# A change to a kernel

A Trainium2 kernel in raw Bass. Each change is traced through the code before it is run; then its result is given, and at the end why.

## The kernel

This version passes the check below. Parts that the changes do not touch are left out, as marked.

~~~python
from contextlib import ExitStack
import concourse.bass as bass
from concourse import mybir
F32 = mybir.dt.float32
F32R = mybir.dt.float32r
BF16 = mybir.dt.bfloat16
FP16 = mybir.dt.float16
I32 = mybir.dt.int32
U32 = mybir.dt.uint32
ALU = mybir.AluOpType
ACT = mybir.ActivationFunctionType
AX_X = mybir.AxisListType.X
P = 128
KIB = 1024
class Chain:
    def __init__(self, eng, sem):
        self.eng, self.sem, self.n = eng, sem, 0
    def __call__(self, ins):
        self.n = self.n + 1
        ins.then_inc(self.sem, 1)
        self.eng.wait_ge(self.sem, self.n)
def gps_layer(nc, x, src, dst, W1, b1, gamma, beta, W2, b2, WqT, bq, WkT, bk, WvT, bv, WoT, bo,
              rwT, w1T, fb1, w2T, fb2, out):
    T, D = x.shape
    NB = -(-T // P)
    TP = NB * P
    LAST = T - (NB - 1) * P
    KC = D // P
    H = 8
    DH = D // H
    NPAIR = H // 2
    TILES = [(c, min(512, TP - c)) for c in range(0, TP, 512)]
    KTILES = [(c, min(512, T - c)) for c in range(0, T, 512)]
    CW = T + 1
    CTILES = [(c, min(512, CW - c)) for c in range(0, CW, 512)]
    NT = len(TILES)
    E = src.shape[0]
    EP = max(p for p in range(1, P + 1) if E % p == 0)
    EC = E // EP
    SC = 4 * P
    NSC = -(-E // SC) + NB
    NSC += NSC % 2
    NCH = 4 * NSC
    NE = rwT.shape[1]
    F = w1T.shape[1]
    FC = F // P
    CAP = 512
    NG = H * NB
    EPS_K, EPS_LN = 1e-6, 1e-5
    q_dram = nc.dram_tensor("q_scratch", [2, D, TP], F32, kind="Internal").ap()
    k_dram = nc.dram_tensor("k_scratch", [2, D, TP], F32, kind="Internal").ap()
    v_dram = nc.dram_tensor("v_scratch", [P, H, NB * P], F32, kind="Internal").ap()
    e_dram = nc.dram_tensor("edge_scratch", [P * NCH, 2], I32, kind="Internal").ap()
    with ExitStack() as ctx:
        def sb(name, shape, dt):
            return ctx.enter_context(nc.sbuf_tensor(name, shape, dt))
        def sem(name):
            return ctx.enter_context(nc.semaphore(name))
        ident = sb("ident", [P, P], F32)
        ones_m = sb("ones_m", [P, P], F32)
        mask_a = sb("mask_a", [P, P], F32)
        mask_b = sb("mask_b", [P, P], F32)
        head_ones = sb("head_ones", [P, P], F32)
        before = sb("before", [P, P], F32)
        iota_f = sb("iota_f", [P, P], F32)
        iota_h = sb("iota_h", [P, TP], FP16)
        ln_mv = sb("ln_mv", [P, NB, 2], F32)
        ln_st = sb("ln_st", [P, NB, 6], F32)
        rstd = sb("rstd", [P, NB], F32)
        nt_a = sb("nt_a", [P, NB], F32)
        nt_i = sb("nt_i", [P, NB], I32)
        rowsum = sb("rowsum", [P, NG], F32)
# ... lines 73 to 75 left out
        deg = sb("deg", [P, NB], F32)
# ... lines 77 to 89 left out
        def at(name, kib, shape, dt):
            return nc.alloc_sbuf_tensor_at(name, shape, dt, offset=arena_base + int(kib * KIB))
        H1 = at("H1", 177, [P, NB, D], F32)
        VV = at("VV", 0, [P, H, NB, P], F32R)
        XT = [at("xt_hi", 40, [P, KC, TP], F32R), at("xt_lo", 60, [P, KC, TP], F32R)]
        WH = [[at(f"w{r}_{'hl'[k]}", 80 + 16 * r + 8 * k, [P, KC, D], F32R) for k in range(2)] for r in range(2)]
        WRAW = [at(f"wraw{r}", 112 + 8 * r, [P, KC, D], F32) for r in range(2)]
        X = at("X", 128, [P, NB, D], F32)
        QF = [at(f"qf{r}", 128 + 15 * r, [P, TP], F32) for r in range(2)]
        QH = [at(f"qh{r}", 133 + 15 * r, [P, TP], F32R) for r in range(2)]
        QL = [at(f"ql{r}", 138 + 15 * r, [P, TP], F32R) for r in range(2)]
# ... lines 101 to 120 left out
        QS = [at(f"qs{r}", 0 + 20 * r, [P, 2, TP], F32R) for r in range(2)]
        KS = [at(f"ks{r}", 10 + 20 * r, [P, TP], F32R) for r in range(2)]
        VS = [at(f"vs{r}", 15 + 20 * r, [P, NB, P], F32R) for r in range(2)]
        PT = [[at(f"pt{r}{'hl'[k]}", 40 + 20 * r + 10 * k, [P, NB, 2 * P], F32R) for k in range(2)] for r in range(2)]
        SN = [at(f"sn{r}", 80 + 5 * r, [P, T], F32) for r in range(2)]
        PR = [at(f"pr{r}", 90 + 5 * r, [P, TP], F32) for r in range(2)]
        OP = at("OP", 100, [P, NPAIR, TP], F32)
        OM = at("OM", 120, [P, NPAIR, TP], F32)
        ON = [at("on_hi", 40, [P, NPAIR, TP], F32R), at("on_lo", 60, [P, NPAIR, TP], F32R)]
        WO = [at("wo_hi", 0, [P, KC, D], F32R), at("wo_lo", 8, [P, KC, D], F32R)]
        WO_RAW = at("wo_raw", 140, [P, KC, D], F32)
# ... lines 132 to 134 left out
        ACC = at("ACC", 157, [P, NB, D], F32)
        CT = at("CT", 105, [P, NB, TP], F32)
        CTR = at("CTR", 105, [P, NB, TP], F32R)
        OHS = [at(f"ohs{r}", 80 + 2.5 * r, [P, TP], BF16) for r in range(8)]
        OHD = [at(f"ohd{r}", 28 + 0.25 * r, [P, P], BF16) for r in range(8)]
        e_load = at("e_load", 24, [P, NCH, 2], I32)
        e_df = at("e_df", 26, [P, NCH], F32)
        oh_dist = [at(f"oh_dist{r}", 16 + 2.5 * r, [P, TP], BF16) for r in range(2)]
        e_sf = at("e_sf", 27, [P, NCH], F32)
        HS = [at("hs_hi", 60, [P, NB, D], F32R), at("hs_lo", 80, [P, NB, D], F32R)]
        G = at("G", 16, [P, KC, TP], F32)
        roots_t = at("roots_t", 100, [1, TP], F32)
        dinv_all = at("dinv_all", 36, [P, TP], F32)
        GR = [at("gr_hi", 177, [P, KC, TP], F32R), at("gr_lo", 16, [P, KC, TP], F32R)]
# ... lines 149 to 153 left out
        XN = [at(f"xn{r}", kib, [P, D], F32) for r, kib in enumerate((36, 38, 3, 5))]
        X2T = [at("x2t_hi", 177, [P, KC, TP], F32R), at("x2t_lo", 40, [P, KC, TP], F32R)]
        RW_RAW = at("rw_raw", 0, [P, KC, NE], F32)
        RW = [at("rw_hi", 1, [P, KC, NE], F32R), at("rw_lo", 2, [P, KC, NE], F32R)]
# ... lines 158 to 162 left out
        LG = at("LG", 100, [P, NB, NE], F32)
        EL = at("EL", 102.5, [P, NB, NE], F32)
        MK = at("MK", 29, [P, NB, NE], F32)
        MR = at("MR", 31.5, [P, NB, NE], F32)
# ... lines 167 to 170 left out
        HF = at("HF", 105, [P, FC, TP], F32)
        HFH = [at("hf_hi", 115, [P, FC, TP], F32R), at("hf_lo", 125, [P, FC, TP], F32R)]
        PS = ctx.enter_context(nc.psum_tensor("PS", [P, 8, 512], F32))
# ... lines 174 to 234 left out
        xr_in = sem("xr_in")
        xr_b = sem("xr_b")
        wo_ps = sem("wo_ps")
        acc_done = sem("acc_done")
        e_ready = sem("e_ready")
        oh_dve = sem("oh_dve")
        oh_dist_done = sem("oh_dist_done")
        oh_act = sem("oh_act")
        ct_ps = sem("ct_ps")
        ct_add = sem("ct_add")
        ct_ready = [sem("ct_ready_even"), sem("ct_ready_odd")]
        dd_ready = sem("dd_ready")
        dr_ps = sem("dr_ps")
        dr_done = sem("dr_done")
        hs_hi = sem("hs_hi")
        hs_lo = sem("hs_lo")
        g_ps = sem("g_ps")
# ... lines 252 to 285 left out
        def blk(b):
            return slice(b * P, (b + 1) * P)
        PARTS = [(0, 4), (4, NB)]
        def pt_banks(b0, b1):
            return ps_flat[:, 3 * 512 + b0 * P:3 * 512 + b1 * P].rearrange("p (b t) -> p b t", b=b1 - b0)
        def row_bcast(v):
            return v.rearrange("(a n) -> a n", a=1).to_broadcast([P, v.shape[0]])
        def w_view(w):
            return w.rearrange("(c p) n -> p c n", p=P)
        @block.sync
        def _(sp):
# ... lines 297 to 316 left out
            def load_head(h, slot):
                rows = bass.ds(h * DH, DH)
                for half in range(2):
                    part = slice(half * DH, (half + 1) * DH)
                    sp.dma_start(QS[slot][part, :, :].bitcast(F32),
                                 q_dram[:, rows, :].rearrange("l d t -> d l t")).then_inc(stack_in[slot], 16)
                    sp.dma_start(KS[slot][part, :].bitcast(F32), k_dram[half, rows, :]).then_inc(stack_in[slot], 16)
                sp.dma_start(VS[slot][:, :, :].bitcast(F32).rearrange("p b d -> p (b d)"),
                             v_dram[:, bass.ds(h, 1), :].rearrange("p a n -> p (a n)")).then_inc(stack_in[slot], 16)
            sp.wait_ge(v_lo, NB)
            sp.dma_start(v_dram, VV[:, :, :, :].bitcast(F32).rearrange("p h b d -> p h (b d)")).then_inc(v_out, 16)
# ... lines 328 to 361 left out
        def _(gp):
            link = Chain(gp, pool)
            nc.gpsimd.memset(X[:, NB - 1, :], 0.0).then_inc(x_pad, 1)
            nc.gpsimd.memset(e_fill[:, :], -1).then_inc(fill_set, 1)
            nc.gpsimd.memset(ones_c[:, :], 1.0)
            nc.gpsimd.memset(ones_m[:, :], 1.0)
# ... lines 368 to 376 left out
            nc.gpsimd.affine_select(out=ident[:, :], in_=ident[:, :], compare_op=ALU.not_equal, fill=1.0,
                                    base=0, pattern=[[-1, P]], channel_multiplier=1)
            nc.gpsimd.affine_select(out=before[:, :], in_=before[:, :], compare_op=ALU.is_gt, fill=0.0,
                                    base=0, pattern=[[1, P]], channel_multiplier=-1)
            nc.gpsimd.iota(iota_f[:, :], pattern=[[1, P]], base=0, channel_multiplier=0,
                           allow_small_or_imprecise_dtypes=True)
            nc.gpsimd.iota(iota_h[:, :], pattern=[[1, TP]], base=0, channel_multiplier=0,
                           allow_small_or_imprecise_dtypes=True).then_inc(const_done, 1)
            gp.wait_ge(fill_out, 64)
            gp.wait_ge(scat_ready, 1)
            for c in range(EC):
                nc.gpsimd.indirect_dma_start(
                    out=e_dram, out_offset=bass.IndirectOffsetOnAxis(ap=pos_i[:, c:c + 1], axis=0),
                    in_=pairs[:, c, :], in_offset=None).then_inc(scat_done, 16)
            gp.wait_ge(edges_placed, 1)
            gp.wait_ge(h1_done, NB)
            gp.wait_ge(ks_ps, 1)
            gp.wait_ge(qk_out[0], 32 * NPAIR)
            gp.wait_ge(qk_out[1], 32 * NPAIR)
            nc.gpsimd.memset(ACC[:, NB - 1, :], 0.0).then_inc(x_pad, 1)
            gp.wait_ge(x_pad, 2)
            gp.dma_start(ACC[:, 0:NB - 1, :], x[0:(NB - 1) * P, :].rearrange("(b p) d -> p b d", p=P)).then_inc(xr_in, 16)
# ... lines 399 to 404 left out
            nc.gpsimd.affine_select(out=head_rows[:, :], in_=head_rows[:, :], compare_op=ALU.is_ge, fill=0.0,
                                    base=DH - 1, pattern=[[-1, D]], channel_multiplier=DH).then_inc(head_rows_done, 1)
            gp.wait_ge(xr_in, 48)
            nc.gpsimd.tensor_tensor(ACC[:, :, :], ACC[:, :, :], bo_all[:, None, :].to_broadcast([P, NB, D]),
                                    ALU.add).then_inc(xr_b, 1)
            for p in range(NPAIR - 1):
                gp.wait_ge(o_out, NB * (p + 1))
                nc.gpsimd.tensor_tensor(OP[:, p, :], OP[:, p, :], OM[:, p, :], ALU.add).then_inc(o_sum, 1)
            gp.wait_ge(wo_lo, 1)
            gp.wait_ge(xr_b, 1)
            nc.gpsimd.memset(CT[:, 7:NB, :], 0.0)
            gp.wait_ge(o_sum, NPAIR)
            nc.gpsimd.memset(CT[:, 3:7, :], 0.0)
            gp.wait_ge(on_lo, NPAIR * NT)
            link(nc.gpsimd.memset(CT[:, 0:3, :], 0.0))
            for b in range(NB):
                nc.gpsimd.tensor_copy(CT[:, b, b * P:(b + 1) * P], ident[:, :]).then_inc(ct_add, 1)
        def one(ap3):
            return ap3.rearrange("p a d -> p (a d)")
        @block.scalar
        def _(act):
            def xt_high(b):
                act.wait_ge(xt_ps, b + 1)
                nc.scalar.activation(XT[0][:, :, bass.ds(b * P, P)],
                                     PS[:, bass.ds(b % 2, 1), :].rearrange("p a (c t) -> p (a c) t", c=KC),
                                     ACT.Copy).then_inc(xt_hi, 1)
            def v_high(b):
                act.wait_ge(v_biased, b + 1)
                nc.scalar.activation(VV[:, :, bass.ds(b, 1), 0:DH].rearrange("p h a d -> p (h a) d"),
                                     vt[:, bass.ds(b % 2, 1), :].rearrange("p a (h d) -> p (a h) d", h=H),
                                     ACT.Copy).then_inc(v_hi, 1)
            xt_high(0)
            xt_high(1)
            for n in range(2):
                act.wait_ge(w_in[n], 16)
                nc.scalar.activation(WH[n][0][:, :, :], WRAW[n][:, :, :], ACT.Copy).then_inc(w_hi, 1)
            with act.Fori(0, NB - 2) as b:
                v_high(b)
# ... lines 443 to 445 left out
            for n in range(2):
                act.wait_ge(w_in[n + 2], 16)
                act.wait_ge((v_ps, h1_ps)[n], NB)
                nc.scalar.activation(WH[n][0][:, :, :], WRAW[n][:, :, :], ACT.Copy).then_inc(w_hi, 1)
            act.wait_ge(bias_in, 16 * 7)
            act.wait_ge(xn_ready, NB)
            act.wait_ge(xt_ps, NB)
            for j in range(2 * NPAIR):
# ... lines 454 to 459 left out
                for t, (c0, w) in enumerate(TILES):
# ... lines 461 to 463 left out
                    nc.scalar.activation(QH[j % 2][:, c0:c0 + w], PS[:, n % 4, 0:w], ACT.Relu,
                                         bias=bias).then_inc(qk_act, 1)
            def exp_step(p, i):
                g = p * (2 * NB) + i
                act.wait_ge(s_neg, g + 1)
                if not (first(p) and i < 2):
                    act.wait_ge(pt_ps, g * 2 - 2)
                nc.scalar.activation(PR[i % 2][:, 0:T], SN[i % 2][:, :], ACT.Exp, scale=-1.0,
                                     bias=negmax[:, i % 2:i % 2 + 1],
                                     accum_out=rowsum[:, bass.ds(g, 1)]).then_inc(p_exp, 1)
            def hi_step(p, i):
                g = p * (2 * NB) + i
                if i % 2 == 0 and not (first(p) and i < 4):
                    act.wait_ge(av_done, p * NB + i // 2 - 1)
                for part, (b0, b1) in enumerate(PARTS):
                    act.wait_ge(pt_ps, g * 2 + (part + 1))
                    nc.scalar.activation(PT[i // 2 % 2][0][:, b0:b1, (i % 2) * P:(i % 2 + 1) * P], pt_banks(b0, b1),
                                         ACT.Copy).then_inc(pt_hi, 1)
            def out_step(p, k):
                a, m = ((OP, OM) if k < NB // 2 else (OM, OP))
                cols = slice((k % (NB // 2)) * 2 * P, (k % (NB // 2) + 1) * 2 * P)
                act.wait_ge(av_done, p * NB + k + 1)
                keep, move = ((slice(0, DH), slice(DH, P)) if k < NB // 2 else (slice(DH, P), slice(0, DH)))
                nc.scalar.activation(one(OP[keep, bass.ds(p, 1), cols]), PS[keep, 6 + k % 2, 0:2 * P], ACT.Copy)
                nc.scalar.activation(one(OM[keep, bass.ds(p, 1), cols]), PS[move, 6 + k % 2, 0:2 * P],
                                     ACT.Copy).then_inc(o_out, 1)
            def first(p):
                return type(p) is int and p == 0
# ... lines 492 to 512 left out
            act.wait_ge(wo_in, 16)
            nc.scalar.activation(WO[0][:, :, :], WO_RAW[:, :, :], ACT.Copy).then_inc(wo_hi, 1)
            act.wait_ge(rt_ps, 1)
            nc.scalar.activation(sums_t[:, :], ps_flat[0:H, 3 * 512:3 * 512 + TP], ACT.Copy).then_inc(rt_done, 1)
            act.wait_ge(av_done, NG // 2)
            for t, (c0, w) in enumerate(TILES):
                for p in range(NPAIR):
                    act.wait_ge(on_f, NPAIR * t + p + 1)
                    nc.scalar.activation(ON[0][:, p, c0:c0 + w], OP[:, p, c0:c0 + w], ACT.Copy).then_inc(on_hi, 1)
            def one_hot(i, par, wait=True):
                nc.scalar.activation(oh_dist[par][:, 0:T], iota_h[:, 0:T], ACT.Abs, scale=-1.0,
                                     bias=e_sf[:, bass.ds(i * 4 + 3, 1)]).then_inc(oh_dist_done, 1)
                act.wait_ge(oh_dist_done, i + 1)
                if wait:
                    act.wait_ge(ct_ps, i - 1)
                nc.scalar.activation(OHS[4 * par + 3][:, 0:T], oh_dist[par][:, 0:T], ACT.Relu, scale=-1.0,
                                     bias=ones_m[:, 0:1]).then_inc(oh_act, 1)
            act.wait_ge(e_ready, 1)
            one_hot(0, 0, wait=False)
            one_hot(1, 1, wait=False)
            act.wait_ge(w2_in, 32)
            nc.scalar.activation(W2H[0][:, :, :], W2_RAW[:, :, :], ACT.Copy).then_inc(w2_hi, 1)
            with act.Fori(1, NSC // 2) as k:
                one_hot(k * 2, 0)
                one_hot(k * 2 + 1, 1)
            act.wait_ge(ct_add, NB + NSC)
            act.wait_ge(dd_ready, 1)
            for b in range(NB):
                if b % 2 == 0:
                    nc.scalar.activation(CTR[:, b, :], CT[:, b, :], ACT.Copy).then_inc(ct_ready[0], 1)
                nc.scalar.activation(HS[0][:, b, :], H1[:, b, :], ACT.Copy, scale=dinv[:, b:b + 1]).then_inc(hs_hi, 1)
                if b == 0:
                    act.wait_ge(rt_ps, 2)
                    nc.scalar.activation(roots_t[:, :], ps_flat[0:1, 5 * 512:5 * 512 + TP], ACT.Copy).then_inc(rt_done, 1)
                if 2 <= b < 2 + NT:
                    c0, w = TILES[b - 2]
                    act.wait_ge(dr_ps, b - 1)
                    nc.scalar.activation(dinv_all[:, c0:c0 + w], PS[:, 6 + (b - 2) % 2, 0:w], ACT.Copy).then_inc(dr_done, 1)
            act.wait_ge(hs_lo, NB)
            for c in range(KC):
                act.wait_ge(bn_done, max(c, 1))
                scale, bias = small[:, c:c + 1], small[:, KC + c:KC + c + 1]
                nc.scalar.activation(GR[0][:, c, :], G[:, c, :], ACT.Relu, scale=scale, bias=bias)
                nc.scalar.activation(G[:, c, :], G[:, c, :], ACT.Relu, scale=scale, bias=bias).then_inc(gr_relu, 1)
            act.wait_ge(g_ps, KC * NT)
            with act.Fori(0, NB) as b:
                act.wait_ge(h2_b, b + 1)
                nc.scalar.activation(one(H2[0][:, bass.ds(b, 1), :]), one(ht[:, bass.ds(b % 2, 1), :]), ACT.Copy,
                                     scale=dinv[:, bass.ds(b, 1)]).then_inc(h2_hi, 1)
            act.wait_ge(f_in, 64)
            for raw, hi in ((RW_RAW, RW[0]), (F1_RAW, F1[0]), (F2_RAW, F2[0])):
                nc.scalar.activation(hi[:, :, :], raw[:, :, :], ACT.Copy).then_inc(f_hi, 1)
            def x2t_high(b):
                act.wait_ge(x2t_ps, b + 1)
                nc.scalar.activation(X2T[0][:, :, blk(b)], PS[:, 2 + b % 2, :].rearrange("p (c t) -> p c t", c=KC),
                                     ACT.Copy).then_inc(x2t_hi, 1)
            def gelu(t, f):
                n, (c0, w) = FC * t + f, TILES[t]
                act.wait_ge(u_ps, n + 1)
                nc.scalar.activation(HF[:, f, c0:c0 + w], PS[:, (6, 7, 0)[n % 3], 0:w], ACT.Gelu,
                                     bias=fb1_sb[:, f:f + 1]).then_inc(u_gelu, 1)
                act.wait_ge(u_gelu, n + 1)
                nc.scalar.activation(HFH[0][:, f, c0:c0 + w], HF[:, f, c0:c0 + w], ACT.Copy).then_inc(u_hi, 1)
            for b in range(8):
                x2t_high(b)
# ... lines 578 to 590 left out
        def _(ve):
            V = nc.vector
            link = Chain(ve, dve)
            def rsqrt(out_t, in_t, n):
                t, ti = nt_a[:, 0:n], nt_i[:, 0:n]
                link(V.tensor_scalar(ti, in_t.bitcast(I32), 1, None, ALU.logical_shift_right))
                link(V.tensor_scalar(out_t.bitcast(I32), ti, float(-0x5F3759DF), -1.0, ALU.add, ALU.mult))
                for _ in range(3):
                    link(V.scalar_tensor_tensor(t, out_t, -0.5, out_t, ALU.mult, ALU.mult))
                    link(V.tensor_tensor(t, t, in_t, ALU.mult))
                    link(V.scalar_tensor_tensor(out_t, t, 1.5, out_t, ALU.add, ALU.mult))
# ... lines 602 to 615 left out
            def layernorm_1(b0, b1):
                layernorm(b0, b1, lambda b: X[:, b, :], lambda b: X[:, b, :], lambda b: None,
                          lambda b: ve.wait_ge(x_in[b], 16), xn_ready)
            layernorm_1(0, 2)
            layernorm_1(2, 6)
            def weight_low(n):
                ve.wait_ge(w_hi, n + 1)
                V.tensor_tensor(WH[n % 2][1][:, :, :], WRAW[n % 2][:, :, :], WH[n % 2][0][:, :, :].bitcast(F32),
                                ALU.subtract).then_inc(w_lo, 1)
            def xt_low(b):
                ve.wait_ge(xt_hi, b + 1)
                V.tensor_tensor(XT[1][:, :, bass.ds(b * P, P)],
                                PS[:, bass.ds(b % 2, 1), :].rearrange("p a (c t) -> p (a c) t", c=KC),
                                XT[0][:, :, bass.ds(b * P, P)].bitcast(F32), ALU.subtract).then_inc(xt_lo, 1)
            def v_bias(b):
                ve.wait_ge(v_ps, b + 1)
                V.tensor_tensor(one(vt[:, bass.ds(b % 2, 1), :]), one(PS[:, bass.ds(b % 2 + 2, 1), :]), bv_all[:, :],
                                ALU.add).then_inc(v_biased, 1)
            def h1_bias(b):
                ve.wait_ge(h1_ps, b + 1)
                V.tensor_tensor(one(H1[:, bass.ds(b, 1), :]), one(PS[:, bass.ds(b % 2 + 4, 1), :]), b1_all[:, :],
                                ALU.add).then_inc(h1_done, 1)
            def v_low(b):
                ve.wait_ge(v_hi, b + 1)
                V.tensor_tensor(VV[:, :, bass.ds(b, 1), DH:P].rearrange("p h a d -> p (h a) d"),
                                vt[:, bass.ds(b % 2, 1), :].rearrange("p a (h d) -> p (a h) d", h=H),
                                VV[:, :, bass.ds(b, 1), 0:DH].rearrange("p h a d -> p (h a) d").bitcast(F32),
                                ALU.subtract).then_inc(v_lo, 1)
# ... lines 644 to 652 left out
            def bucket_total(b):
                V.tensor_scalar(e_mask[:, :], e_bf[:, :], iota_f[0:EP, b:b + 1], None, ALU.is_equal, ALU.add,
                                accum_out=e_tot[0:EP, b:b + 1]).then_inc(etot_ready, 1)
# ... lines 656 to 681 left out
            def edge_offsets():
                ve.wait_ge(epre_ready, 1)
                link(V.tensor_copy(e_cnti[:, :], PS[:, 7, 64:64 + NB]))
                link(V.tensor_scalar(e_cnt[:, :], e_cnti[:, :], float(SC - 1), None, ALU.add))
                link(V.tensor_copy(e_cnti[:, :], e_cnt[:, :]))
                link(V.tensor_scalar(e_cnti[:, :], e_cnti[:, :], 9, None, ALU.logical_shift_right))
                link(V.tensor_copy(e_nsc[:, :], e_cnti[:, :]))
                link(V.tensor_tensor_scan(e_end[:, :], ones_c[:, 0:NB], e_nsc[:, :], 0.0, ALU.mult, ALU.add))
                link(V.tensor_tensor(e_base[:, :], e_end[:, :], e_nsc[:, :], ALU.subtract))
                link(V.tensor_scalar(e_base[:, :], e_base[:, :], float(SC), -1.0, ALU.mult, ALU.add))
                link(V.tensor_tensor(e_base[:, :], PS[:, 7, 0:NB], e_base[:, :], ALU.add))
                link(V.memset(e_pos[:, :], 0.0))
            def edge_bucket(b):
                link(V.tensor_scalar(e_mask[:, :], e_bf[:, :], iota_f[0:EP, b:b + 1], None, ALU.is_equal))
                link(V.tensor_tensor_scan(e_cum[:, :], ones_c[0:EP, 0:EC], e_mask[:, :], 0.0, ALU.mult, ALU.add))
                link(V.scalar_tensor_tensor(e_cum[:, :], e_cum[:, :], e_base[0:EP, b:b + 1], e_mask[:, :],
                                            ALU.add, ALU.mult))
                link(V.tensor_tensor(e_pos[:, :], e_pos[:, :], e_cum[:, :], ALU.add))
            def edge_places():
                link(V.tensor_copy(e_tmp[:, :], e_pos[:, :]))
                link(V.tensor_scalar(pos_i[:, :], e_tmp[:, :], 2, P - 1, ALU.logical_shift_right, ALU.bitwise_and))
                link(V.tensor_scalar(pos_i[:, :], pos_i[:, :], float(NCH), None, ALU.mult))
                link(V.tensor_scalar(e_bkt[:, :], e_tmp[:, :], 9, 2, ALU.logical_shift_right, ALU.logical_shift_left))
                link(V.tensor_tensor(pos_i[:, :], pos_i[:, :], e_bkt[:, :], ALU.add))
                link(V.tensor_scalar(e_tmp[:, :], e_tmp[:, :], 3, None, ALU.bitwise_and))
                link(V.tensor_tensor(pos_i[:, :], pos_i[:, :], e_tmp[:, :], ALU.add))
                link(V.tensor_scalar(pairs[:, :, 0], e_dst[:, :], P - 1, None, ALU.bitwise_and))
                V.tensor_copy(pairs[:, :, 1], e_src[:, :]).then_inc(scat_ready, 1)
            def superchunk_offsets():
                link(V.memset(e_acc[:, :], 0.0))
                for b in range(NB):
                    link(V.scalar_tensor_tensor(e_acc[:, :], iota_f[0:1, 0:NSC], e_end[0:1, b:b + 1], e_acc[:, :],
                                                ALU.is_ge, ALU.add))
                link(V.tensor_scalar(e_acc[:, :], e_acc[:, :], float(NB - 1), float(TP), ALU.min, ALU.mult))
                V.tensor_copy(bkt_row[:, :], e_acc[:, :]).then_inc(edges_placed, 1)
                ve.wait_ge(edges_placed, 1)
            EDGE_J = (NB + 1) // 2
# ... lines 719 to 737 left out
            def first(p):
                return type(p) is int and p == 0
            def neg_step(p, i):
                g = p * (2 * NB) + i
                ve.wait_ge(s_ready, g + 1)
                if not (first(p) and i < 2):
                    ve.wait_ge(p_exp, g - 1)
                V.tensor_scalar(SN[i % 2][:, :], ps_flat[:, 0:T], negr[:, bass.ds(g, 1)], None, ALU.mult, ALU.min,
                                accum_out=negmax[:, i % 2:i % 2 + 1]).then_inc(s_neg, 1)
            def lo_step(p, i):
                g = p * (2 * NB) + i
                q = slice((i % 2) * P, (i % 2 + 1) * P)
                for part, (b0, b1) in enumerate(PARTS):
                    ve.wait_ge(pt_hi, g * 2 + (part + 1))
                    V.tensor_tensor(PT[i // 2 % 2][1][:, b0:b1, q], pt_banks(b0, b1),
                                    PT[i // 2 % 2][0][:, b0:b1, q].bitcast(F32), ALU.subtract).then_inc(pt_lo, 1)
            def att_steps(p):
                for i in range(2 * NB):
                    neg_step(p, i)
                    if i > 0:
                        lo_step(p, i - 1)
                    elif not first(p):
                        lo_step(p - 1, 2 * NB - 1)
# ... lines 761 to 772 left out
            def normalise(t, p):
                n, (c0, w) = NPAIR * t + p, TILES[t]
                ve.wait_ge(r_ps, n + 1)
                V.tensor_tensor(OP[:, p, c0:c0 + w], PS[:, n % 3, 0:w], OP[:, p, c0:c0 + w], ALU.mult).then_inc(on_f, 1)
            def normal_low(t, p):
                n, (c0, w) = NPAIR * t + p, TILES[t]
                ve.wait_ge(on_hi, n + 1)
                V.tensor_tensor(ON[1][:, p, c0:c0 + w], OP[:, p, c0:c0 + w], ON[0][:, p, c0:c0 + w].bitcast(F32),
                                ALU.subtract).then_inc(on_lo, 1)
            steps = [(t, p) for t in range(NT) for p in range(NPAIR)]
            for n, (t, p) in enumerate(steps):
                normalise(t, p)
                if n == 1:
                    ve.wait_ge(wo_hi, 1)
                    V.tensor_tensor(WO[1][:, :, :], WO_RAW[:, :, :], WO[0][:, :, :].bitcast(F32),
                                    ALU.subtract).then_inc(wo_lo, 1)
                if n > 0:
                    normal_low(*steps[n - 1])
            normal_low(*steps[-1])
            ve.wait_ge(edges_back, 16)
            V.tensor_copy(e_df[:, :], e_load[:, :, 0])
            V.tensor_copy(e_sf[:, :], e_load[:, :, 1]).then_inc(e_ready, 1)
            ve.wait_ge(e_ready, 1)
            ve.wait_ge(r_ps, NPAIR * NT)
            for oh in OHS:
                V.memset(oh[:, T:CW], 1.0)
            ct_flat = CT[:, :, :].rearrange("p b t -> p (b t)")
            def one_hots(i, par, wait=True):
                if wait:
                    ve.wait_ge(ct_ps, i - 1)
                for j in range(4):
                    col = bass.ds(i * 4 + j, 1)
                    if j < 3:
                        V.tensor_scalar(OHS[4 * par + j][:, 0:T], iota_h[:, 0:T], e_sf[:, col], None, ALU.is_equal)
                    V.tensor_scalar(OHD[4 * par + j][:, :], iota_h[:, 0:P], e_df[:, col], None,
                                    ALU.is_equal).then_inc(oh_dve, 1)
            def add_counts(i, par):
                off = ve.value_load(bkt_row[0:1, bass.ds(i, 1)], min_val=0, max_val=(NB - 1) * TP)
                ve.wait_ge(ct_ps, i + 1)
                ve.wait_ge(ct_add, i + NB)
                V.tensor_tensor(ct_flat[:, bass.ds(off, CW)], ps_flat[:, par * 2048:par * 2048 + CW],
                                ct_flat[:, bass.ds(off, CW)], ALU.add).then_inc(ct_add, 1)
            one_hots(0, 0, wait=False)
            one_hots(1, 1, wait=False)
            ve.wait_ge(xr_b, 1)
            with ve.Fori(0, NB) as b:
                ve.wait_ge(wo_ps, b + 1)
                V.tensor_tensor(one(ACC[:, bass.ds(b, 1), :]), one(PS[:, bass.ds(b % 4 + 4, 1), :]),
                                one(ACC[:, bass.ds(b, 1), :]), ALU.add).then_inc(acc_done, 1)
            ve.wait_ge(ct_add, NB)
            add_counts(0, 0)
            one_hots(2, 0)
# ... lines 825 to 828 left out
                one_hots(k * 2 + 2, 0)
                add_counts(k * 2 + 1, 1)
            one_hots(NSC - 1, 1)
            add_counts(NSC - 2, 0)
            add_counts(NSC - 1, 1)
            ve.wait_ge(ct_add, NB + NSC)
            link(V.tensor_scalar(deg[:, :], CT[:, :, T], 1.0, None, ALU.add))
            rsqrt(dinv[:, :], deg[:, :], NB)
            V.tensor_copy(deg[:, :], dinv[:, :]).then_inc(dd_ready, 1)
            for b in range(NB):
                if b % 2 == 1:
                    V.tensor_copy(CTR[:, b, :], CT[:, b, :]).then_inc(ct_ready[1], 1)
                ve.wait_ge(hs_hi, b + 1)
                V.scalar_tensor_tensor(HS[1][:, b, :], H1[:, b, :], dinv[:, b:b + 1], HS[0][:, b, :].bitcast(F32),
                                       ALU.mult, ALU.subtract).then_inc(hs_lo, 1)
            ve.wait_ge(w2_hi, 1)
            V.tensor_tensor(W2H[1][:, :, :], W2_RAW[:, :, :], W2H[0][:, :, :].bitcast(F32), ALU.subtract).then_inc(w2_lo, 1)
            ve.wait_ge(dr_done, NT)
            def channel_stats(c):
                for t, (c0, w) in enumerate(TILES):
                    n = NT * c + t
                    ve.wait_ge(g_ps, n + 1)
                    V.tensor_tensor(G[:, c, c0:c0 + w], PS[:, n % 8, 0:w], dinv_all[:, c0:c0 + w],
                                    ALU.mult).then_inc(g_done, 1)
                ve.wait_ge(g_done, NT * (c + 1))
                for t, (c0, w) in enumerate(KTILES):
                    last = V.bn_stats(ln_st[:, t, :], G[:, c, c0:c0 + w])
                link(last)
                link(V.bn_aggr(ln_mv[:, c, :], ln_st[:, 0:NT, :]))
            def batch_norm(c0, c1):
                c, cb = slice(c0, c1), slice(KC + c0, KC + c1)
                link(V.tensor_scalar(var_c[:, c], ln_mv[:, c, 1], EPS_LN, None, ALU.add))
                rsqrt(rstd[:, c], var_c[:, c], c1 - c0)
                link(V.tensor_tensor(small[:, c], gamma_sb[:, c], rstd[:, c], ALU.mult))
                link(V.tensor_tensor(small[:, cb], ln_mv[:, c, 0], small[:, c], ALU.mult))
                V.tensor_tensor(small[:, cb], beta_sb[:, c], small[:, cb], ALU.subtract).then_inc(bn_done, 1)
            def relu_low(c):
                ve.wait_ge(gr_relu, c + 1)
                V.tensor_tensor(GR[1][:, c, :], G[:, c, :], GR[0][:, c, :].bitcast(F32), ALU.subtract).then_inc(gr_lo, 1)
            channel_stats(0)
            channel_stats(1)
# ... lines 870 to 878 left out
            def h2_bias(b):
                ve.wait_ge(h2_ps, b + 1)
                V.tensor_tensor(one(ht[:, bass.ds(b % 2, 1), :]), one(PS[:, bass.ds((b + 4) % 8, 1), :]), b2_all[:, :],
                                ALU.add).then_inc(h2_b, 1)
            def h2_low(b):
                ve.wait_ge(h2_hi, b + 1)
                V.scalar_tensor_tensor(one(H2[1][:, bass.ds(b, 1), :]), one(ht[:, bass.ds(b % 2, 1), :]),
                                       dinv[:, bass.ds(b, 1)], one(H2[0][:, bass.ds(b, 1), :]).bitcast(F32),
                                       ALU.mult, ALU.subtract).then_inc(h2_lo, 1)
            h2_bias(0)
            h2_bias(1)
# ... lines 890 to 898 left out
            def x2_add(b):
                ve.wait_ge(a2_ps, b + 1)
                V.scalar_tensor_tensor(ACC[:, b, :], PS[:, (6, 7, 0, 1)[b % 4], :], dinv[:, b:b + 1], ACC[:, b, :],
                                       ALU.mult, ALU.add).then_inc(x2_done, 1)
            def x2t_low(b):
                ve.wait_ge(x2t_hi, b + 1)
                V.tensor_tensor(X2T[1][:, :, blk(b)], PS[:, 2 + b % 2, :].rearrange("p (c t) -> p c t", c=KC),
                                X2T[0][:, :, blk(b)].bitcast(F32), ALU.subtract).then_inc(x2t_lo, 1)
            def layernorm_2(b0, b1):
                layernorm(b0, b1, lambda b: ACC[:, b, :], lambda b: XN[b % 4][:, :],
                          lambda b: ve.wait_ge(x2t_ps, b - 3) if b >= 4 else None,
                          lambda b: ve.wait_ge(x2_done, b + 1), xn2_ready)
            def hidden_low(t):
                c0, w = TILES[t]
                for f in range(FC):
                    ve.wait_ge(u_hi, FC * t + f + 1)
                    V.tensor_tensor(HFH[1][:, f, c0:c0 + w], HF[:, f, c0:c0 + w], HFH[0][:, f, c0:c0 + w].bitcast(F32),
                                    ALU.subtract).then_inc(u_lo, 1)
# ... lines 917 to 977 left out
        def _(pe):
            MM = nc.tensor.matmul
            def product(out_t, pairs_t):
                steps = [(a[i], b[j]) for a, b in pairs_t for i, j in ((0, 0), (0, 1), (1, 0))]
                for s, (l, r) in enumerate(steps):
                    last = MM(out_t, l, r, start=s == 0, stop=s == len(steps) - 1)
                return last
            pe.wait_ge(const_done, 1)
            def transpose_x(b):
                pe.wait_ge(xn_ready, b + 1)
                if b >= 2:
                    pe.wait_ge(xt_lo, b - 1)
                for c in range(KC):
                    last = nc.tensor.transpose(PS[:, b % 2, c * P:(c + 1) * P], X[:, b, c * P:(c + 1) * P], ident[:, :])
                last.then_inc(xt_ps, 1)
# ... lines 993 to 1011 left out
            def key_sums(j):
                pe.wait_ge(qk_act, NT * (j + 1))
                for b in range(NB):
                    g = 2 * NB * (j - NPAIR) + b
                    last = MM(PS[:, 6, g:g + NB + 1:NB], QF[j % 2][:, blk(b)], head_ones[:, DH - 1:DH + 1],
                              start=True, stop=True)
                if j == 2 * NPAIR - 1:
                    last.then_inc(ks_ps, 1)
                else:
                    last.then_inc(ks_read, 1)
# ... lines 1022 to 1035 left out
            def first(p):
                return type(p) is int and p == 0
            def scores(p, i):
                s = i // NB
                if i % NB == 0:
                    pe.wait_ge(stack_in[s], (p + 1) * 80)
                if not (first(p) and i == 0):
                    pe.wait_ge(s_neg, p * (2 * NB) + i)
                for part in range(2):
                    for t, (c0, w) in enumerate(KTILES):
                        last = MM(PS[:, t, 0:w], QS[s][:, part, blk(i % NB)], KS[s][:, c0:c0 + w],
                                  start=part == 0, stop=part == 1)
                last.then_inc(s_ready, 1)
            def transposes(p, i):
                g = p * (2 * NB) + i
                pe.wait_ge(p_exp, g + 1)
                for part, (b0, b1) in enumerate(PARTS):
                    if not (first(p) and i == 0):
                        pe.wait_ge(pt_lo, g * 2 - (1 - part))
                    for b in range(b0, b1):
                        last = nc.tensor.transpose(PS[:, 3 + b // 4, b % 4 * P:(b % 4 + 1) * P], PR[i % 2][:, blk(b)],
                                                   ident[:, :])
                    last.then_inc(pt_ps, 1)
            def values(p, k, half):
                if half == 0:
                    pe.wait_ge(pt_lo, p * (4 * NB) + 4 * (k + 1))
                    if not (first(p) and k < 2):
                        pe.wait_ge(o_out, p * NB + k - 1)
                for b in range(half * NB // 2, (half + 1) * NB // 2):
                    for part in range(2):
                        last = MM(PS[:, 6 + k % 2, 0:2 * P], VS[k // (NB // 2)][:, b, :], PT[k % 2][part][:, b, :],
                                  start=b == 0 and part == 0, stop=b == NB - 1 and part == 1)
                if half == 1:
                    last.then_inc(av_done, 1)
            def att_steps(p):
                for i in range(2 * NB):
                    scores(p, i)
                    if i > 0:
                        transposes(p, i - 1)
                    elif not first(p):
                        transposes(p - 1, 2 * NB - 1)
                    k, half = ((i - 3) // 2, 0) if i % 2 else ((i - 4) // 2, 1)
                    if k >= 0:
                        values(p, k, half)
                    elif not first(p):
                        values(p - 1, k + NB, half)
# ... lines 1082 to 1094 left out
            def spread_sums(t):
                c0, w = TILES[t]
                for p in range(NPAIR):
                    n = NPAIR * t + p
                    if n >= 3:
                        pe.wait_ge(on_f, n - 2)
                    MM(PS[:, n % 3, 0:w], head_rows[0:H, blk(p)], sums_t[:, c0:c0 + w], start=True, stop=True).then_inc(r_ps, 1)
            def project(t):
                pe.wait_ge(on_lo, NPAIR * (t + 1))
                for b in range(TILES[t][0] // P, (TILES[t][0] + TILES[t][1]) // P):
                    if b >= 4:
                        pe.wait_ge(acc_done, b - 3)
                    product(PS[:, 4 + b % 4, :], [([ON[l][:, c, blk(b)] for l in range(2)],
                                                   [WO[l][:, c, :] for l in range(2)]) for c in range(KC)]).then_inc(wo_ps, 1)
# ... lines 1109 to 1116 left out
            project(1)
            project(2)
            def counts(i, par, wait=True):
                if wait:
                    pe.wait_ge(ct_add, i + NB - 1)
                for j in range(4):
                    if j < 3:
                        pe.wait_ge(oh_dve, i * 4 + (j + 1))
                    else:
                        pe.wait_ge(oh_dve, i * 4 + 4)
                        pe.wait_ge(oh_act, i + 1)
                    for t, (c0, w) in enumerate(CTILES):
                        last = MM(PS[:, 4 * par + t, 0:w], OHD[4 * par + j][:, :], OHS[4 * par + j][:, c0:c0 + w],
                                  start=j == 0, stop=j == 3)
                last.then_inc(ct_ps, 1)
            pe.wait_ge(acc_done, NB)
            pe.wait_ge(on_f, NPAIR * NT)
            with pe.Fori(0, NSC // 2) as k:
                counts(k * 2, 0)
                counts(k * 2 + 1, 1)
            pe.wait_ge(ct_add, NB + NSC)
            pe.wait_ge(dd_ready, 1)
            for b in range(NB):
# ... lines 1140 to 1142 left out
            def spread_roots(t):
                c0, w = TILES[t]
                MM(PS[:, 6 + t % 2, 0:w], ones_m[0:1, :], roots_t[:, c0:c0 + w], start=True, stop=True).then_inc(dr_ps, 1)
            def agg1(n, b):
                c, (c0, w) = n // NT, TILES[n % NT]
                for l in range(2):
                    last = MM(PS[:, n % 8, 0:w], HS[l][:, b, c * P:(c + 1) * P], CTR[:, b, c0:c0 + w],
                              start=b == 0 and l == 0, stop=b == NB - 1 and l == 1)
                if b == NB - 1:
                    last.then_inc(g_ps, 1)
            for b in range(NB):
                pe.wait_ge(ct_ready[b % 2], b // 2 + 1)
                pe.wait_ge(hs_lo, b + 1)
                for n in range(2 * NT):
                    agg1(n, b)
                if b == 0:
                    spread_roots(0)
                    spread_roots(1)
# ... lines 1161 to 1169 left out
            def h2_part(b, c):
                for k, (i, j) in enumerate(((0, 0), (0, 1), (1, 0))):
                    last = MM(PS[:, (b + 4) % 8, :], GR[i][:, c, blk(b)], W2H[j][:, c, :],
                              start=c == 0 and k == 0, stop=c == KC - 1 and k == 2)
                if c == KC - 1:
                    last.then_inc(h2_ps, 1)
# ... lines 1176 to 1188 left out
            def agg2(b):
                if b < 4:
                    pe.wait_ge(h2_b, (3, 4, 5, 6)[b])
                else:
                    pe.wait_ge(x2_done, b - 3)
                for d in range(NB):
                    if b == 0:
                        pe.wait_ge(h2_lo, d + 1)
                    for l in range(2):
                        last = MM(PS[:, A2_BANKS[b % 4], :], CTR[:, d, blk(b)], H2[l][:, d, :],
                                  start=d == 0 and l == 0, stop=d == NB - 1 and l == 1)
                last.then_inc(a2_ps, 1)
            def transpose_x2(b):
                pe.wait_ge(xn2_ready, b + 1)
                if b >= 2:
                    pe.wait_ge(x2t_lo, b - 1)
                for c in range(KC):
                    last = nc.tensor.transpose(PS[:, 2 + b % 2, c * P:(c + 1) * P], XN[b % 4][:, c * P:(c + 1) * P],
                                               ident[:, :])
                last.then_inc(x2t_ps, 1)
            def logits(b):
                pe.wait_ge(x2t_lo, b + 1)
                if b == 0:
                    pe.wait_ge(f_lo, 3)
                product(PS[:, 4 + b // 8, b % 8 * NE:(b % 8 + 1) * NE],
                        [([X2T[l][:, c, blk(b)] for l in range(2)], [RW[l][:, c, :] for l in range(2)])
                         for c in range(KC)]).then_inc(lg_ps, 1)
            U_BANKS = (6, 7, 0)
            def hidden(t, f):
                n, (c0, w) = FC * t + f, TILES[t]
                pe.wait_ge(x2t_lo, (c0 + w) // P)
                if n >= 3:
                    pe.wait_ge(u_gelu, n - 2)
                else:
                    pe.wait_ge(x2_done, NB)
                product(PS[:, U_BANKS[n % 3], 0:w], [([F1[l][:, c, blk(f)] for l in range(2)],
                                                      [X2T[l][:, c, c0:c0 + w] for l in range(2)])
                                                     for c in range(KC)]).then_inc(u_ps, 1)
            def ffn_out(b):
                if b >= 3:
                    pe.wait_ge(y_done, b - 2)
                pe.wait_ge(u_lo, FC * (b // 4 + 1))
                product(PS[:, 1 + b % 3, :], [([HFH[l][:, f, blk(b)] for l in range(2)], [F2[l][:, f, :] for l in range(2)])
                                              for f in range(FC)]).then_inc(y_ps, 1)
# ... lines 1233 to 1273 left out
_TRANSPOSED = {'L0_mix_Wq', 'L0_mix_Wk', 'L0_mix_Wv', 'L0_mix_Wo', 'L0_ffn_router_w', 'L0_ffn_w1', 'L0_ffn_w2'}
_INS = ['x', 'src', 'dst', 'L0_gnn_W1', 'L0_gnn_b1', 'L0_gnn_gamma', 'L0_gnn_beta', 'L0_gnn_W2', 'L0_gnn_b2',
        'L0_mix_Wq', 'L0_mix_bq', 'L0_mix_Wk', 'L0_mix_bk', 'L0_mix_Wv', 'L0_mix_bv', 'L0_mix_Wo', 'L0_mix_bo',
        'L0_ffn_router_w', 'L0_ffn_w1', 'L0_ffn_b1', 'L0_ffn_w2', 'L0_ffn_b2']
def kernel(**inputs):
# ... lines 1279 to 1284 left out
    for name in _INS:
# ... lines 1286 to 1288 left out
        args.append(nc.dram_tensor(f"in_{name}_dram", a.shape, _mybir.dt.from_np(a.dtype), kind="ExternalInput").ap())
    x = inputs['x']
    out = nc.dram_tensor("out_0_dram", x.shape, _mybir.dt.float32, kind="ExternalOutput").ap()
# ... lines 1292 to 1295 left out
~~~

## The check

Each version is built for the chip and then run in the instruction-level simulator with its race detector on. The run must end, and the outputs must be finite and agree with the reference within bounds. A version can fail by a data race, a semaphore race, a deadlock, NaN or inf, wrong values, a read of memory that it has not written, or a refusal by the build. The simulator fills memory that was never written with NaN and refuses most reads of bytes that still belong to an earlier tile. The race detector takes semaphore waits and drains, with what follows from them, as order. Queue order serves between TensorE's matmuls and transposes, except in the row-tile case below; on another engine it does not order a compute instruction's write after an earlier compute instruction's read, whatever the distance. It also counts as data races, when nothing orders them, two engines on one PSUM bank and 32-partition quadrant, reads included; two matmuls from different row tiles of one tiling mode into one bank and quadrant; and two Pool instructions in which different Q7 cores both read or both write the same 16 partitions, the cores being counted from each operand's start partition. A wait on an engine's compute instruction covers its earlier compute instructions. Most reads of SBUF or PSUM bytes last written under another tensor's name are refused, padding included.

## Change 1, to the kernel above

~~~diff
--- before.py
+++ after.py
@@ -63,7 +63,8 @@
         head_ones = sb("head_ones", [P, P], F32)
         before = sb("before", [P, P], F32)
         iota_f = sb("iota_f", [P, P], F32)
-        iota_h = sb("iota_h", [P, TP], FP16)
+        iota_d = sb("iota_d", [P, P], FP16)
+        iota_s = sb("iota_s", [P, TP], FP16)
         ln_mv = sb("ln_mv", [P, NB, 2], F32)
         ln_st = sb("ln_st", [P, NB, 6], F32)
         rstd = sb("rstd", [P, NB], F32)
@@ -139,7 +140,7 @@
         OHD = [at(f"ohd{r}", 28 + 0.25 * r, [P, P], BF16) for r in range(8)]
         e_load = at("e_load", 24, [P, NCH, 2], I32)
         e_df = at("e_df", 26, [P, NCH], F32)
-        oh_dist = [at(f"oh_dist{r}", 16 + 2.5 * r, [P, TP], BF16) for r in range(2)]
+        e_half = at("e_half", 16, [P, NCH], F32)
         e_sf = at("e_sf", 27, [P, NCH], F32)
         HS = [at("hs_hi", 60, [P, NB, D], F32R), at("hs_lo", 80, [P, NB, D], F32R)]
         G = at("G", 16, [P, KC, TP], F32)
@@ -238,11 +239,11 @@
         acc_done = sem("acc_done")
         e_ready = sem("e_ready")
         oh_dve = sem("oh_dve")
-        oh_dist_done = sem("oh_dist_done")
         oh_act = sem("oh_act")
         ct_ps = sem("ct_ps")
         ct_add = sem("ct_add")
-        ct_ready = [sem("ct_ready_even"), sem("ct_ready_odd")]
+        ct_ready = sem("ct_ready")
+        deg_done = sem("deg_done")
         dd_ready = sem("dd_ready")
         dr_ps = sem("dr_ps")
         dr_done = sem("dr_done")
@@ -380,7 +381,9 @@
                                     base=0, pattern=[[1, P]], channel_multiplier=-1)
             nc.gpsimd.iota(iota_f[:, :], pattern=[[1, P]], base=0, channel_multiplier=0,
                            allow_small_or_imprecise_dtypes=True)
-            nc.gpsimd.iota(iota_h[:, :], pattern=[[1, TP]], base=0, channel_multiplier=0,
+            nc.gpsimd.iota(iota_d[:, :], pattern=[[1, P]], base=0, channel_multiplier=0,
+                           allow_small_or_imprecise_dtypes=True)
+            nc.gpsimd.iota(iota_s[:, :], pattern=[[1, TP]], base=-1, channel_multiplier=0,
                            allow_small_or_imprecise_dtypes=True).then_inc(const_done, 1)
             gp.wait_ge(fill_out, 64)
             gp.wait_ge(scat_ready, 1)
@@ -412,13 +415,14 @@
                 nc.gpsimd.tensor_tensor(OP[:, p, :], OP[:, p, :], OM[:, p, :], ALU.add).then_inc(o_sum, 1)
             gp.wait_ge(wo_lo, 1)
             gp.wait_ge(xr_b, 1)
-            nc.gpsimd.memset(CT[:, 7:NB, :], 0.0)
+            nc.gpsimd.memset(CT[:, 7:NB, :], 1.0)
             gp.wait_ge(o_sum, NPAIR)
-            nc.gpsimd.memset(CT[:, 3:7, :], 0.0)
+            nc.gpsimd.memset(CT[:, 3:7, :], 1.0)
             gp.wait_ge(on_lo, NPAIR * NT)
-            link(nc.gpsimd.memset(CT[:, 0:3, :], 0.0))
+            link(nc.gpsimd.memset(CT[:, 0:3, :], 1.0))
             for b in range(NB):
-                nc.gpsimd.tensor_copy(CT[:, b, b * P:(b + 1) * P], ident[:, :]).then_inc(ct_add, 1)
+                nc.gpsimd.affine_select(out=CT[:, b, 0:CW], in_=CT[:, b, 0:CW], compare_op=ALU.is_ge, fill=0.0,
+                                        base=-1 - b * P, pattern=[[1, CW]], channel_multiplier=-1).then_inc(ct_add, 1)
         def one(ap3):
             return ap3.rearrange("p a d -> p (a d)")
         @block.scalar
@@ -519,27 +523,23 @@
                 for p in range(NPAIR):
                     act.wait_ge(on_f, NPAIR * t + p + 1)
                     nc.scalar.activation(ON[0][:, p, c0:c0 + w], OP[:, p, c0:c0 + w], ACT.Copy).then_inc(on_hi, 1)
-            def one_hot(i, par, wait=True):
-                nc.scalar.activation(oh_dist[par][:, 0:T], iota_h[:, 0:T], ACT.Abs, scale=-1.0,
-                                     bias=e_sf[:, bass.ds(i * 4 + 3, 1)]).then_inc(oh_dist_done, 1)
-                act.wait_ge(oh_dist_done, i + 1)
+            def steps_up(i, par, wait=True):
                 if wait:
                     act.wait_ge(ct_ps, i - 1)
-                nc.scalar.activation(OHS[4 * par + 3][:, 0:T], oh_dist[par][:, 0:T], ACT.Relu, scale=-1.0,
-                                     bias=ones_m[:, 0:1]).then_inc(oh_act, 1)
+                for j in (2, 3):
+                    nc.scalar.activation(OHS[4 * par + j][:, 0:CW], iota_s[:, 0:CW], ACT.Sign,
+                                         bias=e_half[:, bass.ds(i * 4 + j, 1)]).then_inc(oh_act, 1)
             act.wait_ge(e_ready, 1)
-            one_hot(0, 0, wait=False)
-            one_hot(1, 1, wait=False)
+            steps_up(0, 0, wait=False)
+            steps_up(1, 1, wait=False)
             act.wait_ge(w2_in, 32)
             nc.scalar.activation(W2H[0][:, :, :], W2_RAW[:, :, :], ACT.Copy).then_inc(w2_hi, 1)
             with act.Fori(1, NSC // 2) as k:
-                one_hot(k * 2, 0)
-                one_hot(k * 2 + 1, 1)
+                steps_up(k * 2, 0)
+                steps_up(k * 2 + 1, 1)
             act.wait_ge(ct_add, NB + NSC)
             act.wait_ge(dd_ready, 1)
             for b in range(NB):
-                if b % 2 == 0:
-                    nc.scalar.activation(CTR[:, b, :], CT[:, b, :], ACT.Copy).then_inc(ct_ready[0], 1)
                 nc.scalar.activation(HS[0][:, b, :], H1[:, b, :], ACT.Copy, scale=dinv[:, b:b + 1]).then_inc(hs_hi, 1)
                 if b == 0:
                     act.wait_ge(rt_ps, 2)
@@ -791,21 +791,20 @@
             normal_low(*steps[-1])
             ve.wait_ge(edges_back, 16)
             V.tensor_copy(e_df[:, :], e_load[:, :, 0])
-            V.tensor_copy(e_sf[:, :], e_load[:, :, 1]).then_inc(e_ready, 1)
+            link(V.tensor_copy(e_sf[:, :], e_load[:, :, 1]))
+            V.tensor_scalar(e_half[:, :], e_sf[:, :], -1.0, 0.5, ALU.mult, ALU.add).then_inc(e_ready, 1)
             ve.wait_ge(e_ready, 1)
             ve.wait_ge(r_ps, NPAIR * NT)
-            for oh in OHS:
-                V.memset(oh[:, T:CW], 1.0)
             ct_flat = CT[:, :, :].rearrange("p b t -> p (b t)")
             def one_hots(i, par, wait=True):
                 if wait:
                     ve.wait_ge(ct_ps, i - 1)
                 for j in range(4):
                     col = bass.ds(i * 4 + j, 1)
-                    if j < 3:
-                        V.tensor_scalar(OHS[4 * par + j][:, 0:T], iota_h[:, 0:T], e_sf[:, col], None, ALU.is_equal)
-                    V.tensor_scalar(OHD[4 * par + j][:, :], iota_h[:, 0:P], e_df[:, col], None,
-                                    ALU.is_equal).then_inc(oh_dve, 1)
+                    if j < 2:
+                        V.tensor_scalar(OHS[4 * par + j][:, 0:CW], iota_s[:, 0:CW], e_sf[:, col], None, ALU.is_ge)
+                    V.tensor_scalar(OHD[4 * par + j][:, :], iota_d[:, :], e_df[:, col], 1.0 if j < 2 else 0.5,
+                                    ALU.is_equal, ALU.mult).then_inc(oh_dve, 1)
             def add_counts(i, par):
                 off = ve.value_load(bkt_row[0:1, bass.ds(i, 1)], min_val=0, max_val=(NB - 1) * TP)
                 ve.wait_ge(ct_ps, i + 1)
@@ -832,12 +831,14 @@
             add_counts(NSC - 2, 0)
             add_counts(NSC - 1, 1)
             ve.wait_ge(ct_add, NB + NSC)
-            link(V.tensor_scalar(deg[:, :], CT[:, :, T], 1.0, None, ALU.add))
+            link(V.tensor_tensor(deg[:, :], CT[:, :, T], CT[:, :, 0], ALU.subtract))
+            V.tensor_scalar(deg[:, :], deg[:, :], 1.0, None, ALU.max).then_inc(deg_done, 1)
+            ve.wait_ge(deg_done, 1)
             rsqrt(dinv[:, :], deg[:, :], NB)
             V.tensor_copy(deg[:, :], dinv[:, :]).then_inc(dd_ready, 1)
             for b in range(NB):
-                if b % 2 == 1:
-                    V.tensor_copy(CTR[:, b, :], CT[:, b, :]).then_inc(ct_ready[1], 1)
+                link(V.tensor_tensor(CTR[:, b, 0:TP - 1], CT[:, b, 1:TP], CT[:, b, 0:TP - 1], ALU.subtract))
+                V.tensor_scalar(CTR[:, b, TP - 1:TP], CT[:, b, TP - 1:TP], 0.0, None, ALU.mult).then_inc(ct_ready, 1)
                 ve.wait_ge(hs_hi, b + 1)
                 V.scalar_tensor_tensor(HS[1][:, b, :], H1[:, b, :], dinv[:, b:b + 1], HS[0][:, b, :].bitcast(F32),
                                        ALU.mult, ALU.subtract).then_inc(hs_lo, 1)
@@ -1120,11 +1121,9 @@
                 if wait:
                     pe.wait_ge(ct_add, i + NB - 1)
                 for j in range(4):
-                    if j < 3:
-                        pe.wait_ge(oh_dve, i * 4 + (j + 1))
-                    else:
-                        pe.wait_ge(oh_dve, i * 4 + 4)
-                        pe.wait_ge(oh_act, i + 1)
+                    pe.wait_ge(oh_dve, i * 4 + (j + 1))
+                    if j >= 2:
+                        pe.wait_ge(oh_act, i * 2 + (j - 1))
                     for t, (c0, w) in enumerate(CTILES):
                         last = MM(PS[:, 4 * par + t, 0:w], OHD[4 * par + j][:, :], OHS[4 * par + j][:, c0:c0 + w],
                                   start=j == 0, stop=j == 3)
@@ -1151,7 +1150,7 @@
                 if b == NB - 1:
                     last.then_inc(g_ps, 1)
             for b in range(NB):
-                pe.wait_ge(ct_ready[b % 2], b // 2 + 1)
+                pe.wait_ge(ct_ready, b + 1)
                 pe.wait_ge(hs_lo, b + 1)
                 for n in range(2 * NT):
                     agg1(n, b)
~~~

### Trace

1. Hunks in order.
- `iota_h` is replaced by `iota_d` [P,P] and `iota_s` [P,TP], both FP16.
- `oh_dist` is removed; `e_half` [P,NCH] F32 sits at 16 KiB.
- Semaphores: `oh_dist_done` goes, `ct_ready` becomes one, `deg_done` is new.
- Pool: two iotas, `iota_s` with base -1; `CT` is set to 1.0; `affine_select` in place on `CT[:, b, 0:CW]` replaces the `ident` copy.
- ScalarE: `steps_up` writes `OHS[4*par+2]` and `[+3]` with `Sign`, two `oh_act` increments per step; the even `CTR` copies go.
- VectorE: `e_half`; the `OHS` memsets go; `one_hots` uses `is_ge` for j<2 and weight 0.5 on `OHD` for j≥2; `deg` by difference; `CTR` by shifted difference of `CT` for every b.
- TensorE: waits on `oh_act` and `ct_ready` recounted.

2. Sizes. `XT` at 40 and 60 KiB with KC·TP·4 bytes, `QF`, `QH` and `QL` 5 KiB apart: TP=1280, KC=4, NB=10, NT=3. `V.memset(oh[:, T:CW], 1.0)` on a TP-wide tile gives CW ≤ 1280. T itself and E are not printed. `e_df` at 26 and `e_sf` at 27 give NCH ≤ 256, so `e_half` lies in 16–17 KiB. Growth is 256 bytes per partition for `iota_d`; FP16 holds -1..1278 exactly.

3. Arithmetic of the steps. `iota_s[c] = c-1`. For j<2, `OHS[c] = (c-1 >= src)`: 0 at c=0, 1 from c=src+1. For j≥2, `Sign(c-1 + 0.5 - src)`: the argument is never 0, +1 from c=src+1, -1 before. With weight 0.5 an edge gives ±0.5, so column c+1 minus column c is 1 at c=src and 0 elsewhere, as for j<2. Column T minus column 0 is 1 per edge in both forms: src=T-1 gives c=T, T-1 ≥ T-1 true. Padding entries hold -1, so `is_equal` against `iota_d` 0..127 gives a zero `OHD` row. Values ±1, 0.5 are exact in BF16 and the sums in fp32.

4. Self loop and degree. The `affine_select` keeps 1.0 where `c - 1 - bP - p >= 0` and fills 0.0 otherwise; the passing `before` line shows the same form keeping c-p>0. The difference is 1 at c=bP+p, the identity. For a real node, `CT[T]-CT[0]` = 1 + in-degree, equal to the old count plus 1.0. For padded rows bP+p ≥ T it is 0, and `max` with 1.0 gives 1, so `rsqrt` stays finite. Column T of `CTR` becomes `1.0 - CT[T]` when T+1<TP, finite, in a padded column; the old code also held counts there, and `bn_stats` reads `KTILES`, up to T only. Whether the left-out lines use padded rows cannot be seen.

5. In-place shifted subtract. `CT` and `CTR` are both at 105 KiB. The write to column c follows reads of c and c+1 in ascending order. The Trainium skill, VectorE: DVE Perf Modes, states that `tensor_tensor` cannot use the two-port modes, the ones that break overlapping operands. One execution of this instruction cannot race with itself. The next instruction reads `CT[:, b, TP-1]`, which `CTR[:, b, 0:TP-1]` leaves unwritten, so its last writer is the memset under the name `CT` (or `add_counts`, if T=TP-1). All TP columns of `CTR[:, b]` are then written under `CTR` before `pe.wait_ge(ct_ready, b + 1)`. The earlier reads `CT[:, :, T]` and `CT[:, :, 0]` are under `link`. For b=1.., block b-1's `CTR` bytes are not read as `CT`. This place closes on printed lines; how the builder treats the partial overlap is not shown.

6. Pool. The last memset is under `link`, and a wait covers the earlier two memsets, so each `affine_select` reads written bytes; all operands start at partition 0 with 128 partitions. `ct_add` still receives NB increments. `const_done` sits on the last iota and covers `iota_d`.

7. `e_half`. Written after `link` on `e_sf`; `e_ready` is on that write and covers `e_df`. Bytes 16–17 KiB last served `VS[0]` (15–20 KiB); VectorE has by then waited on `on_hi`, which follows ScalarE's `av_done, NG // 2`. `act.wait_ge(e_ready, 1)` precedes its reads. `G` later overwrites 16 KiB behind `g_ps`, downstream of `ct_ps` and `oh_act`. Closed.

8. First writes to `OHS`. Slots 2,3,6,7 (85, 87.5, 95, 97.5 KiB) are now ScalarE's, over `SN` and `PR`. Their readers precede `av_done`, waited on by ScalarE. VectorE's `ve.wait_ge(r_ps, NPAIR * NT)` protected against `sums_t`, whose place is left out; ScalarE inherits it through `on_f` = 12, since `normalise` for n=11 waits `r_ps` 12. The removed memset carried no wait, and column T is now written by the 0:CW writes.

9. Counts. `steps_up(i)` brings `oh_act` to 2i+1, 2i+2; TensorE waits 2i+1 at j=2 and 2i+2 at j=3: i=0 gives 1,2; i=5 gives 11,12; last 2·NSC. Reuse of parity par waits `ct_ps ≥ i-1`, which is `counts(i-2)`: i=2 waits 1. No cycle arises. `ct_ready` rises once per b on VectorE; its loop waits `hs_hi`, from ScalarE behind `dd_ready`, already raised. The removed `oh_dist_done` wait was ScalarE's wait on itself; it ordered `oh_dist` and, as a side effect, covered earlier ScalarE instructions. Slot rewrites stay ordered through `ct_ps`. `W2H[0]` is covered by `w2_hi`.

10. `deg` and its neighbours. Line one is linked; the `max` increments `deg_done` and is waited on. `rsqrt` reads `in_t` = `deg` in the shift and in `tensor_tensor(t, t, in_t)`, all linked, so `tensor_copy(deg, dinv)` is ordered. Does `deg_done` upset `Chain`? `link.n` counts only its own increments on `dve`, and the new links lie outside every `Fori`, so the counts agree. `dinv` reads by `HS[1]` follow the last link.

11. Legality. `ACT.Sign` with a `[P,1]` fp32 bias and FP16 input, BF16 output in SBUF: the Trainium skill, ScalarE: Activation LUTs, lists sign among the table functions and says the compiler places table loads. F32R output from VectorE `tensor_tensor` and `tensor_scalar` in SBUF has two or one SBUF inputs starting at partition 0. `CTR` values are small integers, exact in any rounding. One semaphore is added, two removed net of `ct_ready`, so the count falls by one.

12. Weighing. No printed line yields an unordered access, a miscounted wait or a wrong value. The riskiest new access is the shifted in-place write of `CTR` over `CT`, closed by its `link` and by `pe.wait_ge(ct_ready, b + 1)`; next is ScalarE's first write into `OHS[2]`, closed by the `on_f` and `av_done` waits. A refusal of the overlapping operands or of `Sign` remains possible but is not shown. The version is expected to pass.

Verdict before the run: it passes the check (chance of passing: 72 in 100).

### Result

The version passed the check.

## Why change 1 passed

A near version read memory that it had not written, or went out of bounds:

~~~text
RuntimeError: Attempt to read data for sbuf tensor CTR_112 (id: 100) accessed memory that's potentially conflicting with
  - CT_111 (line 92, 
~~~

From that version to this one:

~~~diff
--- before.py
+++ after.py
@@ -838,5 +838,6 @@
             V.tensor_copy(deg[:, :], dinv[:, :]).then_inc(dd_ready, 1)
             for b in range(NB):
-                V.tensor_tensor(CTR[:, b, 0:TP - 1], CT[:, b, 1:TP], CT[:, b, 0:TP - 1], ALU.subtract).then_inc(ct_ready, 1)
+                link(V.tensor_tensor(CTR[:, b, 0:TP - 1], CT[:, b, 1:TP], CT[:, b, 0:TP - 1], ALU.subtract))
+                V.tensor_scalar(CTR[:, b, TP - 1:TP], CT[:, b, TP - 1:TP], 0.0, None, ALU.mult).then_inc(ct_ready, 1)
                 ve.wait_ge(hs_hi, b + 1)
                 V.scalar_tensor_tensor(HS[1][:, b, :], H1[:, b, :], dinv[:, b:b + 1], HS[0][:, b, :].bitcast(F32),
~~~

The weakest place is the rewrite of `CT` into `CTR`, two names for the same bytes at 105 KiB. The shifted subtract writes only `CTR[:, b, 0:TP - 1]`, columns 0 to 1278 for TP=1280. TensorE reads whole tiles: `agg1` takes `CTR[:, b, c0:c0 + w]`, and the last entry of `TILES`, (1024, 256), ends at column 1279.

The deciding rule comes from the check: most reads of bytes last written under another tensor's name are refused, padding included. In the near version column 1279 was last written as `CT`, and the message names that pair, `CTR_112` against `CT_111`. It does not name the reader, which is likely `agg1` at n=2, b=0.

This version adds `V.tensor_scalar(CTR[:, b, TP - 1:TP], CT[:, b, TP - 1:TP], 0.0, None, ALU.mult)`, which writes that column under `CTR` and carries the `ct_ready` increment. The `link` on the subtract orders this write after the subtract's read of the same column through `CT[:, b, 1:TP]`; by the check, queue order on VectorE would not. In the original kernel the full copies into `CTR[:, b, :]` covered the column.

The near fault falls on a padding column, so it is likely one of naming only; not run on a chip.

The trace in hindsight. The forecast was right. Step 5 decided it, finding all TP columns of `CTR[:, b]` written under `CTR` before `pe.wait_ge(ct_ready, b + 1)`. One statement in step 11 is too wide: if T+1<TP, column T of `CTR` is `1.0 - CT[T]`, and `CT[T]` takes 0.5 per edge with j≥2, so this padded column can hold half-integers, not only "small integers"; the conclusion stands. Step 12 credits the `link`, but step 5 never states what it orders: the write of column TP-1 after the subtract's read of it. Step 7 took `VS[0]` as the last user of 16–17 KiB with tensor placements left out; steps 4 and 8 also rested on left-out lines. The pass settles, for the build and simulator, the overlapping operands, `ACT.Sign` and the padded rows. The ascending order of the in-place subtract on a chip is not run.

To carry over. When a full copy into an aliased name is replaced by a shifted or narrower write, compare the columns written under the new name with the widest later read, padding included, and check that any patch write on the same engine waits for the earlier read of those bytes.
